# A change to a kernel

A Trainium2 kernel in raw Bass. Each change is traced through the code before it is run; then its result is given, and at the end why.

## The inputs

From the reference program:

~~~python
kernel_name = 'mk_adaln_d1_jaxref_r8_2581e8'
~~~

The reference program's inputs, by name, type and shape:

~~~text
L0_attn_x: float32 [16, 512, 128]
L0_attn_Wq: float32 [128, 128]
L0_attn_bq: float32 [128]
L0_attn_Wk: float32 [128, 128]
L0_attn_bk: float32 [128]
L0_attn_Wv: float32 [128, 128]
L0_attn_bv: float32 [128]
L0_attn_Wo: float32 [128, 128]
L0_attn_bo: float32 [128]
L0_attn_ln_g: float32 [128]
L0_attn_ln_b: float32 [128]
L0_ffn_router_w: float32 [128, 8]
L0_ffn_w_in: float32 [8, 128, 128]
L0_ffn_b_in: float32 [8, 128]
L0_ffn_w_out: float32 [8, 128, 128]
L0_ffn_b_out: float32 [8, 128]
L0_c: float32 [16, 128]
L0_wmod: float32 [128, 768]
~~~

## The kernel

This version passes the check below. Parts that the changes do not touch are left out, as marked.

~~~python
from contextlib import ExitStack
import concourse.bass as bass
from concourse import mybir
F32 = mybir.dt.float32
F32R = mybir.dt.float32r
ALU = mybir.AluOpType
ACT = mybir.ActivationFunctionType
AX = mybir.AxisListType
P = 128
LN_EPS = 1e-5
GATE_MIN = 0.25
HEAD_DIM = 8
DMA = 16
def adaln_block(nc, x, Wq, bq, Wk, bk, Wv, bv, Wo, bo, ln_g, ln_b, router_w, w_in, b_in, w_out, b_out, c, wmod, out, gate_scratch, route_scratch):
    NB, NTOK, C = x.shape
    T = NTOK // P
    NE = router_w.shape[1]
    HEADS = C // HEAD_DIM
    NMOD = wmod.shape[1] // C
    U = 4
    ON_POOL = (1, 3, 5)
    PARTS = 4
    assert C == P and NTOK == 512 and NE == 8 and w_in.shape[2] == P and NMOD == 6
    gb_scratch = nc.dram_tensor("gb_scratch", (NB, P), F32, kind="Internal").ap()
    x_v = x.rearrange("b (p t) c -> b p (t c)", t=T)
    out_v = out.rearrange("b (p t) c -> b p (t c)", t=T)
    with ExitStack() as ctx:
        def sb(name, shape, dt=F32):
            return ctx.enter_context(nc.sbuf_tensor(name, shape, dt))
        def sem(name):
            return ctx.enter_context(nc.semaphore(name))
        ident = sb("ident", [P, P])
# ... lines 33 to 42 left out
        NROW = NE + 3
# ... lines 44 to 47 left out
        bq_bc = sb("bq_bc", [P, P])
        rw = sb("rw", [P, NE])
        win = sb("win", [P, NE, P])
        win_hi = sb("win_hi", [P, NE, P], F32R)
        win_lo = sb("win_lo", [P, NE, P], F32R)
        wout = sb("wout", [P, NE, P])
        bout = sb("bout", [P, P])
        c_sb = sb("c_sb", [NB, P])
        silu_c = sb("silu_c", [NB, P])
        silu_cT = sb("silu_cT", [P, NB])
        wmod_sb = sb("wmod_sb", [P, NMOD, P])
        modT = sb("modT", [P, NB, 4])
        gsign_b = sb("gsign_b", [NB, P])
# ... lines 61 to 119 left out
        lshift = sb("lshift", [P, T, NE])
        elg = sb("elg", [P, T, NE])
        esum = sb("esum", [P, T])
        einv = sb("einv", [P, T])
        chosen = sb("chosen", [P, T, NE])
        echosen = sb("echosen", [P, T, NE])
        gate2 = sb("gate2", [P, T, P])
        gateT = sb("gateT", [P, 2, NTOK])
        gate_bc = sb("gate_bc", [P, 2, NE, NTOK])
        u = sb("u", [P, U, NTOK])
        v = sb("v", [P, U, NTOK])
        yg = sb("yg", [P, T, P])
        pH = ctx.enter_context(nc.psum_tensor("pH", [P, 2, NTOK], F32))
        pC = ctx.enter_context(nc.psum_tensor("pC", [P, NTOK], F32))
        pY = ctx.enter_context(nc.psum_tensor("pY", [P, NTOK], F32))
        pB = ctx.enter_context(nc.psum_tensor("pB", [P, NTOK], F32))
        pQV = ctx.enter_context(nc.psum_tensor("pQV", [P, T, 2, P], F32))
        pA = ctx.enter_context(nc.psum_tensor("pA", [P, NTOK], F32))
        pQV_flat = pQV[:, :, :, :].rearrange("p t w c -> p (t w c)")
        pQT = pQV_flat[:, 0:NTOK]
        pS = pC[:, 0:P]
        pSSQ = pB[:, T * NE:T * NE + T]
        s = {n: sem(n) for n in (
            "x_loaded c_loaded w_loaded rows_loaded bias_loaded experts_loaded const_set const_ready silu_ready tr_silu tr_w tr_rows siluT_ready cols_ready "
            "w_hi_ready attn_w_ready wo_gain_ready bv_ready mm_mod mm_ga prep_mod gate_steps ga_ready gates_stored gates_loaded gb_ready gb_stored gb_loaded "
            "win_hi_ready bout_zero expert_w_ready "
            "st1_done mv1_done ve1_done rstd1_ready nmr1_ready xn1_ready "
            "hT_done modA_ready hhi_ready hlo_ready kT_done kmax_done kbmax_done kshift_ready ek_exp kinv_ready qv_done qb_ready qmax_done qs_ready v_ready "
            "eq_ready qsum_done qinv_ready qn_ready ekT_done ek_ready qT_done qT_ready state_done s1_done s2_done smean_done s_ready out_done "
            "outT_ready sq_ready ssq_done veo_done rstdo_ready xg_ready wog_ready wo_done x1_ready st2_done mv2_done ve2_done rstd2_ready nmr2_ready xn2_ready "
            "modB_ready h2T_done h2hi_ready h2lo_ready logits_done lg_ready top_done top2_done cut_done lshift_ready elg_ready "
            "esum_done einv_done chosen_done gate2_ready gateT_done gateT_ready "
            "row_stored mm1_done gelu_done v_done vp_done mm2_done yg_ready out_ready stored"
        ).split() + [f"part{j}_{half}" for j in range(PARTS) for half in range(2)]}
        def w(eng, name, value):
            if not (isinstance(value, int) and value <= 0):
                eng.wait_ge(s[name], value)
        def weighed(b, e):
            if e < 0:
                b, e = b - 1, e + NE
            mine = [i for i in range(NE) if (i in ON_POOL) == (e in ON_POOL)]
            return "vp_done" if e in ON_POOL else "v_done", len(mine) * b + mine.index(e) + 1
        N_FULL = NB - 4
        def run(eng, step, after={}):
            for b in (-4, -3, -2, -1, 0):
                step(b, b % 2)
                if b in after:
                    after[b]()
            with eng.Fori(1, N_FULL - 2, 2) as i:
                step(i, 1)
                step(i + 1, 0)
            for b in range(N_FULL - 1, NB + 1):
                step(b, b % 2)
        def has(b, stage):
            return not isinstance(b, int) or 0 <= b + stage < NB
        block = ctx.enter_context(nc.Block())
        @block.sync
        def _(sp):
            sp.dma_start(x_all[:, 0, :, :], x_v[0]).then_inc(s["x_loaded"], DMA)
            for j, wt in enumerate((Wq, Wv, Wk, Wo)):
                sp.dma_start(w_nat[:, j, :], wt).then_inc(s["w_loaded"], DMA)
            sp.dma_start(bq_bc[:, :], bq.rearrange("(a n) -> a n", a=1).to_broadcast([P, P])).then_inc(s["bias_loaded"], DMA)
            sp.dma_start(bo_bc[:, :], bo.rearrange("(a n) -> a n", a=1).to_broadcast([NB, P])).then_inc(s["bias_loaded"], DMA)
            sp.dma_start(bv_mask[:, :], bv.rearrange("(a n) -> a n", a=1).to_broadcast([P, P])).then_inc(s["bias_loaded"], DMA)
            def load_experts():
                sp.dma_start(rw[:, :], router_w).then_inc(s["experts_loaded"], DMA)
                sp.dma_start(win[:, :, :], w_in.rearrange("e d h -> d e h")).then_inc(s["experts_loaded"], DMA)
                sp.dma_start(wout[:, :, :], w_out.rearrange("e h d -> h e d")).then_inc(s["experts_loaded"], DMA)
                sp.wait_ge(s["bout_zero"], 1)
                sp.dma_start(bout[0:NE, :], b_out).then_inc(s["experts_loaded"], DMA)
            def spread_mod_gates():
                sp.wait_ge(s["ga_ready"], 3)
                sp.dma_start(gate_scratch, ga_rows[:, :, :].rearrange("b w c -> b (w c)")).then_inc(s["gates_stored"], DMA)
                sp.wait_ge(s["gates_stored"], DMA)
                sp.dma_start(gates[:, :, :, :].rearrange("p b w c -> p (b w c)"),
                             gate_scratch.rearrange("(a b) n -> a (b n)", a=1).to_broadcast([P, NB * 2 * P])).then_inc(s["gates_loaded"], DMA)
            def spread_moe_gates():
                sp.wait_ge(s["gb_ready"], 1)
                sp.dma_start(gb_scratch, gb_rows[:, :]).then_inc(s["gb_stored"], DMA)
                sp.wait_ge(s["gb_stored"], DMA)
                sp.dma_start(gb_bc[:, :, :].rearrange("p b c -> p (b c)"),
                             gb_scratch.rearrange("(a b) n -> a (b n)", a=1).to_broadcast([P, NB * P])).then_inc(s["gb_loaded"], DMA)
            def step(b, par):
                nxt = (par + 1) % 2
                if has(b, 5):
                    sp.wait_ge(s["x_loaded"], DMA * (b + 5))
                    sp.dma_start(x_all[:, b + 5, :, :], x_v[b + 5]).then_inc(s["x_loaded"], DMA)
                if isinstance(b, int) and b == -3:
                    spread_mod_gates()
                if isinstance(b, int) and b == -2:
                    spread_moe_gates()
                if has(b, -1):
                    sp.wait_ge(s["out_ready"], b)
                    sp.dma_start(out_v[b - 1], x_all[:, b - 1, :, :]).then_inc(s["stored"], DMA)
                if has(b, 1):
                    sp.wait_ge(s["gateT_ready"], b + 2)
                    sp.dma_start(route_scratch[nxt], gateT[0:NE, nxt, :]).then_inc(s["row_stored"], DMA)
                    sp.wait_ge(s["row_stored"], DMA * (b + 2))
                    for j in range(PARTS):
                        es = slice(j * NE // PARTS, (j + 1) * NE // PARTS)
                        sp.dma_start(gate_bc[:, nxt, es, :].rearrange("p e n -> p (e n)"),
                                     route_scratch[nxt, es, :].rearrange("(a e) n -> a (e n)", a=1).to_broadcast([P, NE // PARTS * NTOK])
                                     ).then_inc(s[f"part{j}_{nxt}"], DMA)
            run(sp, step, after={-4: load_experts})
            sp.wait_ge(s["stored"], DMA * NB)
        @block.gpsimd
        def _(pool):
            pool.memset(neg_half[:, :], -0.5)
            pool.memset(ones_col[:, :], 1.0)
            pool.memset(ident[:, :], 0.0).then_inc(s["const_set"], 1)
            pool.wait_ge(s["const_set"], 1)
            pool.affine_select(out=ident[:, :], in_=ident[:, :], compare_op=ALU.not_equal, fill=1.0, base=0,
                               pattern=[[-1, P]], channel_multiplier=1).then_inc(s["const_ready"], 1)
            def masks():
                pool.memset(blockmask[:, :], 1.0).then_inc(s["const_set"], 1)
                pool.wait_ge(s["const_set"], 2)
                bm = blockmask[:, :].rearrange("p (h d) -> p h d", d=HEAD_DIM)
                pool.affine_select(out=bm, in_=bm, compare_op=ALU.is_ge, fill=0.0, base=0,
                                   pattern=[[-HEAD_DIM, HEADS], [0, HEAD_DIM]], channel_multiplier=1).then_inc(s["const_set"], 1)
                pool.wait_ge(s["const_set"], 3)
                pool.affine_select(out=bm, in_=bm, compare_op=ALU.is_ge, fill=0.0, base=HEAD_DIM - 1,
                                   pattern=[[HEAD_DIM, HEADS], [0, HEAD_DIM]], channel_multiplier=-1).then_inc(s["const_ready"], 1)
                pool.memset(gate2[:, :, :], 0.0)
                pool.memset(top2[:, :, :], 3.0e38).then_inc(s["const_ready"], 1)
            def expert_parts():
                pool.wait_ge(s["win_hi_ready"], 1)
                pool.tensor_tensor(win_lo[:, :, :], win[:, :, :], win_hi[:, :, :].bitcast(F32), ALU.subtract).then_inc(s["expert_w_ready"], 1)
            def rstd_L(n):
                pool.wait_ge(s["ve1_done"], n + 1)
                w(pool, "xn1_ready", T * n)
                pool.tensor_tensor(rstd1[:, :], ve1[:, :], neg_half[:, :], ALU.pow).then_inc(s["rstd1_ready"], 1)
            def mod_A(n):
                pool.tensor_copy(modA[:, :], modT[:, n, 0:2]).then_inc(s["modA_ready"], 1)
            def mod_B(n, par):
                w(pool, "h2hi_ready", n - 1)
                pool.tensor_copy(modB[:, par, :], modT[:, n, 2:4]).then_inc(s["modB_ready"], 1)
            def gated_const(n):
                pool.tensor_tensor(x_all[:, n, :, :], x_all[:, n, :, :],
                                   gates[:, n, 1, :].unsqueeze(1).to_broadcast([P, T, P]), ALU.add).then_inc(s["xg_ready"], 1)
                pool.tensor_tensor(wog[:, :], wo_gain[:, :], gates[:, n, 0, :], ALU.mult).then_inc(s["wog_ready"], 1)
            def rstd_O(n):
                pool.wait_ge(s["veo_done"], n + 1)
                pool.tensor_tensor(rstd_o[:, :], ve_o[:, :], neg_half[:, :], ALU.pow).then_inc(s["rstdo_ready"], 1)
            def h2_low(n, par):
                pool.wait_ge(s["h2hi_ready"], n + 1)
                pool.tensor_tensor(h2_lo[:, par, :], h2[:, :], h2_hi[:, par, :].bitcast(F32), ALU.subtract).then_inc(s["h2lo_ready"], 1)
            def weigh(b, par, e):
                pool.wait_ge(s["gelu_done"], NE * b + e + 1)
                pool.wait_ge(s[f"part{e * PARTS // NE}_{par}"], DMA // 2 * (b + 2 - par))
                w(pool, "mm2_done", NE * b + e - U + 1)
                pool.tensor_tensor(v[:, e % U, :], u[:, e % U, :], gate_bc[:, par, e, :], ALU.mult).then_inc(s["vp_done"], 1)
            def residual2(b):
                pool.wait_ge(s["yg_ready"], b + 1)
                pool.tensor_tensor(x_all[:, b, :, :], x_all[:, b, :, :], yg[:, :, :], ALU.add).then_inc(s["out_ready"], 1)
            def h_low(n):
                pool.wait_ge(s["hhi_ready"], n + 1)
                pool.tensor_tensor(h_lo[:, :], h[:, :], h_hi[:, :].bitcast(F32), ALU.subtract).then_inc(s["hlo_ready"], 1)
            def rstd_B(n):
                pool.wait_ge(s["ve2_done"], n + 1)
                w(pool, "xn2_ready", T * n)
                pool.tensor_tensor(rstd2[:, :], ve2[:, :], neg_half[:, :], ALU.pow).then_inc(s["rstd2_ready"], 1)
# ... lines 281 to 313 left out
        def _(act):
            act.dma_start(c_sb[:, :], c).then_inc(s["c_loaded"], DMA)
            act.dma_start(wmod_sb[:, :, :], wmod.rearrange("k (j c) -> k j c", j=NMOD)).then_inc(s["c_loaded"], DMA)
            act.dma_start(rows[0:NE, :], b_in).then_inc(s["rows_loaded"], DMA)
            for j, r in enumerate((bk, ln_g, ln_b)):
                act.dma_start(rows[NE + j:NE + j + 1, :], r.rearrange("(a n) -> a n", a=1)).then_inc(s["rows_loaded"], DMA)
            act.wait_ge(s["c_loaded"], DMA * 2)
            act.activation(silu_c[:, :], c_sb[:, :], ACT.Silu).then_inc(s["silu_ready"], 1)
            act.wait_ge(s["tr_w"], 4)
            act.activation(wqv_hi[:, :, :].rearrange("p a c -> p (a c)"), pQT[:, 0:2 * P], ACT.Copy).then_inc(s["w_hi_ready"], 1)
            act.activation(wk_hi[:, :], pQT[:, 2 * P:3 * P], ACT.Copy).then_inc(s["w_hi_ready"], 1)
            act.activation(woT[:, :], pQT[:, 3 * P:4 * P], ACT.Copy).then_inc(s["w_hi_ready"], 1)
            def expert_parts():
                act.wait_ge(s["experts_loaded"], DMA * 4)
                act.activation(win_hi[:, :, :], win[:, :, :], ACT.Copy).then_inc(s["win_hi_ready"], 1)
            def h_evac(n):
                act.wait_ge(s["hT_done"], n + 1)
                act.wait_ge(s["modA_ready"], n + 1)
                act.activation(h[:, :], pA[:, :], ACT.Identity, bias=modA[:, 1:2], scale=modA[:, 0:1])
                act.activation(h_hi[:, :], pA[:, :], ACT.Identity, bias=modA[:, 1:2], scale=modA[:, 0:1]).then_inc(s["hhi_ready"], 1)
            def h2_evac(n, par):
                act.wait_ge(s["h2T_done"], n + 1)
                act.wait_ge(s["modB_ready"], n + 1)
                w(act, "h2lo_ready", n)
                act.activation(h2[:, :], pB[:, :], ACT.Identity, bias=modB[:, par, 1:2], scale=modB[:, par, 0:1])
                act.activation(h2_hi[:, par, :], pB[:, :], ACT.Identity, bias=modB[:, par, 1:2], scale=modB[:, par, 0:1]).then_inc(s["h2hi_ready"], 1)
            def ln1_apply(n):
                act.wait_ge(s["nmr1_ready"], n + 1)
                w(act, "hT_done", n)
                for t in range(T):
                    act.activation(xn1[:, t, :], x_all[:, n, t, :], ACT.Identity, bias=nmr1[:, t:t + 1], scale=rstd1[:, t:t + 1]).then_inc(s["xn1_ready"], 1)
            def ln2_apply(n):
                act.wait_ge(s["nmr2_ready"], n + 1)
                w(act, "h2T_done", n)
                for t in range(T):
                    act.activation(xn2[:, t, :], x_all[:, n, t, :], ACT.Identity, bias=nmr2[:, t:t + 1], scale=rstd2[:, t:t + 1]).then_inc(s["xn2_ready"], 1)
            def exp_k(n):
                act.wait_ge(s["kshift_ready"], n + 1)
                act.activation(ekT[:, :], pA[:, :], ACT.Exp, bias=kshift[:, 0:1], accum_out=ksum[:, :]).then_inc(s["ek_exp"], 1)
            def exp_q(n):
                act.wait_ge(s["qs_ready"], n + 1)
                act.activation(eq[:, :, :], qs[:, :, :], ACT.Exp).then_inc(s["eq_ready"], 1)
            def exp_router(n):
                act.wait_ge(s["lshift_ready"], n + 1)
                act.activation(elg[:, :, :], lshift[:, :, :], ACT.Exp).then_inc(s["elg_ready"], 1)
            def ek_evac(n):
                act.wait_ge(s["ekT_done"], n + 1)
                act.activation(ek[:, :, :].rearrange("p t c -> p (t c)"), pA[:, :], ACT.Copy).then_inc(s["ek_ready"], 1)
            def qT_evac(n):
                act.wait_ge(s["qT_done"], n + 1)
                act.activation(qT[:, :], pQT, ACT.Copy).then_inc(s["qT_ready"], 1)
            def v_evac(n):
                act.wait_ge(s["qb_ready"], n + 1)
                act.activation(v_sb[:, :, :], pQV[:, :, 1, :], ACT.Copy).then_inc(s["v_ready"], 1)
            def outT_evac(n):
                act.wait_ge(s["out_done"], n + 1)
                act.activation(sq[:, :], pC[:, :], ACT.Square).then_inc(s["sq_ready"], 1)
                act.activation(outT[:, :], pC[:, :], ACT.Copy).then_inc(s["outT_ready"], 1)
            def gateT_evac(n, par):
                act.wait_ge(s["gateT_done"], n + 1)
                w(act, "row_stored", DMA * (n - 1))
                w(act, "mm2_done", NE * (n - 2) + 1)
                act.activation(gateT[:, par, :], pB[:, :], ACT.Copy).then_inc(s["gateT_ready"], 1)
            def gelu(b, e):
                act.wait_ge(s["mm1_done"], NE * b + e + 1)
                w(act, *weighed(b, e - U))
                act.activation(u[:, e % U, :], pH[:, e % 2, :], ACT.Gelu_apprx_tanh, bias=cols[:, e:e + 1]).then_inc(s["gelu_done"], 1)
            def step(b, par):
                Y, M, B, A2, A1, L = (has(b, k) for k in range(-1, 5))
                nxt = (par + 1) % 2
# ... lines 384 to 422 left out
        def _(pe):
            mm = pe.matmul
            pe.wait_ge(s["const_ready"], 1)
            pe.wait_ge(s["silu_ready"], 1)
            pe.transpose(pH[:, 0, 0:NB], silu_c[:, :], ident[0:NB, 0:NB]).then_inc(s["tr_silu"], 1)
            pe.wait_ge(s["w_loaded"], DMA * 4)
            for j in range(4):
                pe.transpose(pQT[:, j * P:(j + 1) * P], w_nat[:, j, :], ident[:, :]).then_inc(s["tr_w"], 1)
            pe.wait_ge(s["rows_loaded"], DMA * 4)
            pe.transpose(pC[:, 0:NROW], rows[:, :], ident[0:NROW, 0:NROW]).then_inc(s["tr_rows"], 1)
            pe.wait_ge(s["siluT_ready"], 1)
            for i, j in enumerate((1, 0, 4, 3)):
                m = mm(pB[:, i * NB:(i + 1) * NB], wmod_sb[:, j, :], silu_cT[:, :], start=True, stop=True)
            m.then_inc(s["mm_mod"], 1)
            mm(pY[0:NB, 0:P], silu_cT[:, :], wmod_sb[:, 2, :], start=True, stop=True)
            mm(pY[0:NB, 2 * P:3 * P], silu_cT[:, :], wmod_sb[:, 5, :], start=True, stop=True)
            pe.wait_ge(s["cols_ready"], 2)
            pe.wait_ge(s["w_hi_ready"], 3)
            mm(pY[0:NB, P:2 * P], lnb_bc[:, :], woT[:, :], start=True, stop=True).then_inc(s["mm_ga"], 1)
            pe.wait_ge(s["attn_w_ready"], 2)
            def router_here():
                pe.wait_ge(s["experts_loaded"], DMA * 4)
            def experts_here():
                pe.wait_ge(s["expert_w_ready"], 1)
                pe.wait_ge(s["gb_ready"], 1)
            def hT(n):
                pe.wait_ge(s["xn1_ready"], T * (n + 1))
                w(pe, "ek_ready", n)
                for t in range(T):
                    i = pe.transpose(pA[:, t * P:(t + 1) * P], xn1[:, t, :], ident[:, :])
                i.then_inc(s["hT_done"], 1)
            def kT(n):
                pe.wait_ge(s["hlo_ready"], n + 1)
                mm(pA[:, :], wk_hi[:, :], h_hi[:, :], start=True, stop=False)
                mm(pA[:, :], wk_lo[:, :], h_hi[:, :], start=False, stop=False)
                mm(pA[:, :], wk_hi[:, :], h_lo[:, :], start=False, stop=True).then_inc(s["kT_done"], 1)
            def qv(n):
                w(pe, "qT_ready", n)
                hi = wqv_hi[:, :, :].rearrange("p a c -> p (a c)")
                lo = wqv_lo[:, :, :].rearrange("p a c -> p (a c)")
                for t in range(T):
                    o = pQV[:, t, :, :].rearrange("p a c -> p (a c)")
                    ts = slice(t * P, (t + 1) * P)
                    mm(o, h_hi[:, ts], hi, start=True, stop=False)
                    mm(o, h_hi[:, ts], lo, start=False, stop=False)
                    i = mm(o, h_lo[:, ts], hi, start=False, stop=True)
                i.then_inc(s["qv_done"], 1)
            def ek_back(n):
                pe.wait_ge(s["ek_exp"], n + 1)
                for t in range(T):
                    i = pe.transpose(pA[:, t * P:(t + 1) * P], ekT[:, t * P:(t + 1) * P], ident[:, :])
                i.then_inc(s["ekT_done"], 1)
            def q_turn(n):
                pe.wait_ge(s["v_ready"], n + 1)
                pe.wait_ge(s["qn_ready"], n + 1)
                qf = qn[:, :, :].rearrange("p a d -> p (a d)")
                for t in range(T):
                    i = pe.transpose(pQT[:, t * P:(t + 1) * P], qf[:, t * P:(t + 1) * P], ident[:, :])
                i.then_inc(s["qT_done"], 1)
            def state(n):
                pe.wait_ge(s["v_ready"], n + 1)
                pe.wait_ge(s["ek_ready"], n + 1)
                w(pe, "x1_ready", T * n)
                for t in range(T):
                    i = mm(pS, ek[:, t, :], v_sb[:, t, :], start=(t == 0), stop=(t == T - 1))
                i.then_inc(s["state_done"], 1)
            def attend(n):
                pe.wait_ge(s["s_ready"], n + 1)
                pe.wait_ge(s["qT_ready"], n + 1)
                mm(pC[:, :], s3[:, :], qT[:, :], start=True, stop=True).then_inc(s["out_done"], 1)
            def ssq(n):
                pe.wait_ge(s["sq_ready"], n + 1)
                w(pe, "lg_ready", n)
                w(pe, "top_done", T * n)
                for t in range(T):
                    i = mm(pSSQ[:, t:t + 1], sq[:, t * P:(t + 1) * P], ones_col[:, :], start=True, stop=True)
                i.then_inc(s["ssq_done"], 1)
            def project(n):
                pe.wait_ge(s["outT_ready"], n + 1)
                pe.wait_ge(s["wog_ready"], n + 1)
                for t in range(T):
                    i = mm(pC[:, t * P:(t + 1) * P], outT[:, t * P:(t + 1) * P], wog[:, :], start=True, stop=True)
                i.then_inc(s["wo_done"], 1)
            def h2T(n):
                pe.wait_ge(s["xn2_ready"], T * (n + 1))
                w(pe, "gateT_ready", n)
                for t in range(T):
                    i = pe.transpose(pB[:, t * P:(t + 1) * P], xn2[:, t, :], ident[:, :])
                i.then_inc(s["h2T_done"], 1)
            def logits(n):
                pe.wait_ge(s["h2hi_ready"], n + 1)
                for t in range(T):
                    i = mm(pB[:, t * NE:(t + 1) * NE], h2[:, t * P:(t + 1) * P], rw[:, :], start=True, stop=True)
                i.then_inc(s["logits_done"], 1)
            def gate_turn(n):
                pe.wait_ge(s["gate2_ready"], n + 1)
                w(pe, "veo_done", n + 2 if not isinstance(n, int) else min(n + 2, NB))
                for t in range(T):
                    i = pe.transpose(pB[:, t * P:(t + 1) * P], gate2[:, t, :], ident[:, :])
                i.then_inc(s["gateT_done"], 1)
            def hidden(b, par, e):
                if e == 0:
                    pe.wait_ge(s["h2lo_ready"], b + 1)
                w(pe, "gelu_done", NE * b + e - 1)
                o = pH[:, e % 2, :]
                mm(o, win_hi[:, e, :], h2_hi[:, par, :], start=True, stop=False)
                mm(o, win_lo[:, e, :], h2_hi[:, par, :], start=False, stop=False)
                mm(o, win_hi[:, e, :], h2_lo[:, par, :], start=False, stop=True).then_inc(s["mm1_done"], 1)
            def combine(b, par, e):
                if e == 0:
                    pe.wait_ge(s["gateT_ready"], b + 1)
                    w(pe, "yg_ready", b)
                    for t in range(T):
                        mm(pY[:, t * P:(t + 1) * P], gateT[:, par, t * P:(t + 1) * P], bout[:, :], start=(t == 0), stop=False, skip_group_check=True)
                w(pe, *weighed(b, e))
                for t in range(T):
                    i = mm(pY[:, t * P:(t + 1) * P], v[:, e % U, t * P:(t + 1) * P], wout[:, e, :], start=False, stop=(e == NE - 1), skip_group_check=True)
                i.then_inc(s["mm2_done"], 1)
            def step(b, par):
                Y, M, B, A2, A1, L = (has(b, k) for k in range(-1, 5))
                nxt = (par + 1) % 2
# ... lines 544 to 589 left out
                    combine(b, par, 4)
                if A1:
                    q_turn(b + 3)
            run(pe, step, after={-2: router_here, -1: experts_here})
        @block.vector
        def _(dve):
            dve.memset(bout[:, :], 0.0).then_inc(s["bout_zero"], 1)
            pmod = pB[:, 0:4 * NB].rearrange("p (i b) -> p i b", b=NB)
            def hold_gate(sign, mag, src, dst, done):
                dve.tensor_scalar(sign, src, 0.0, 2.0, ALU.is_ge, ALU.mult)
                dve.tensor_copy(mag, src).then_inc(s["gate_steps"], 1)
                hold_gate.count += 1
                dve.wait_ge(s["gate_steps"], hold_gate.count)
                dve.scalar_tensor_tensor(out=mag, in0=mag, scalar=-1.0, in1=src, op0=ALU.mult, op1=ALU.max).then_inc(s["gate_steps"], 1)
                hold_gate.count += 1
                dve.wait_ge(s["gate_steps"], hold_gate.count)
                dve.tensor_scalar(mag, mag, GATE_MIN, None, ALU.max).then_inc(s["gate_steps"], 1)
                hold_gate.count += 1
                dve.wait_ge(s["gate_steps"], hold_gate.count)
                dve.scalar_tensor_tensor(out=dst, in0=sign, scalar=-1.0, in1=mag, op0=ALU.add, op1=ALU.mult).then_inc(s[done], 1)
            hold_gate.count = 0
            def attention_parts():
                dve.wait_ge(s["tr_silu"], 1)
                dve.tensor_copy(silu_cT[:, :], pH[:, 0, 0:NB]).then_inc(s["siluT_ready"], 1)
                dve.wait_ge(s["tr_rows"], 1)
                dve.tensor_copy(cols[:, :], pC[:, 0:NROW]).then_inc(s["cols_ready"], 1)
                dve.wait_ge(s["cols_ready"], 1)
                dve.tensor_copy(lnb_bc[:, :], cols[:, NE + 2:NE + 3].to_broadcast([P, NB])).then_inc(s["cols_ready"], 1)
                dve.wait_ge(s["mm_mod"], 1)
                for i, plus in enumerate((1.0, 0.0, 1.0, 0.0)):
                    dve.tensor_scalar(modT[:, :, i], pmod[:, i, :], plus, None, ALU.add).then_inc(s["prep_mod"], 1)
                dve.wait_ge(s["w_hi_ready"], 3)
                dve.tensor_tensor(wqv_lo[:, :, :].rearrange("p a c -> p (a c)"), pQT[:, 0:2 * P],
                                  wqv_hi[:, :, :].rearrange("p a c -> p (a c)").bitcast(F32), ALU.subtract).then_inc(s["attn_w_ready"], 1)
                dve.tensor_tensor(wk_lo[:, :], pQT[:, 2 * P:3 * P], wk_hi[:, :].bitcast(F32), ALU.subtract).then_inc(s["attn_w_ready"], 1)
                dve.wait_ge(s["bias_loaded"], DMA * 3)
                dve.tensor_scalar(wo_gain[:, :], woT[:, :], cols[:, NE + 1:NE + 2], None, ALU.mult).then_inc(s["wo_gain_ready"], 1)
                dve.wait_ge(s["mm_ga"], 1)
                hold_gate(gsign_a[:, :], gabs_a[:, :], pY[0:NB, 0:P], ga_rows[:, 0, :], "ga_ready")
                dve.tensor_tensor(attn_const[:, :], pY[0:NB, P:2 * P], bo_bc[:, :], ALU.add).then_inc(s["ga_ready"], 1)
                dve.wait_ge(s["ga_ready"], 2)
                dve.tensor_tensor(ga_rows[:, 1, :], ga_rows[:, 0, :], attn_const[:, :], ALU.mult).then_inc(s["ga_ready"], 1)
            def state_parts():
                dve.wait_ge(s["const_ready"], 3)
                dve.tensor_tensor(bv_mask[:, :], bv_mask[:, :], blockmask[:, :], ALU.mult).then_inc(s["bv_ready"], 1)
                hold_gate(gsign_b[:, :], gabs_b[:, :], pY[0:NB, 2 * P:3 * P], gb_rows[:, :], "gb_ready")
                dve.wait_ge(s["bv_ready"], 1)
            def x_here(n):
                dve.wait_ge(s["x_loaded"], DMA * (n + 1))
            def ln1_stats(n):
                for t in range(T):
                    dve.bn_stats(st1[:, t, :], x_all[:, n, t, :]).then_inc(s["st1_done"], 1)
            def ln1_stats_here(n):
                dve.wait_ge(s["st1_done"], T * n + T)
            def ln1_var(n):
                for t in range(T):
                    dve.bn_aggr(mv1[:, t, :], st1[:, t, :]).then_inc(s["mv1_done"], 1)
                dve.wait_ge(s["mv1_done"], T * n + T)
                dve.tensor_scalar(ve1[:, :], mv1[:, :, 1], LN_EPS, None, ALU.add).then_inc(s["ve1_done"], 1)
            def ln1_offset(n):
                dve.wait_ge(s["rstd1_ready"], n + 1)
                w(dve, "xn1_ready", T * n)
                dve.scalar_tensor_tensor(out=nmr1[:, :], in0=mv1[:, :, 0], scalar=-1.0, in1=rstd1[:, :],
                                         op0=ALU.mult, op1=ALU.mult).then_inc(s["nmr1_ready"], 1)
            def k_max(n):
                dve.wait_ge(s["kT_done"], n + 1)
                dve.tensor_reduce(kmax[:, :], pA[:, :], AX.X, ALU.max).then_inc(s["kmax_done"], 1)
                dve.wait_ge(s["kmax_done"], n + 1)
                dve.tensor_tensor(kbmax[:, :], kmax[:, :], cols[:, NE:NE + 1], ALU.add).then_inc(s["kbmax_done"], 1)
                dve.wait_ge(s["kbmax_done"], n + 1)
                dve.tensor_tensor(kshift[:, :], cols[:, NE:NE + 1], kbmax[:, :], ALU.subtract).then_inc(s["kshift_ready"], 1)
            def q_bias(n):
                dve.wait_ge(s["qv_done"], n + 1)
                dve.tensor_tensor(qs[:, :, :].rearrange("p (t h) d -> p t (h d)", t=T), pQV[:, :, 0, :],
                                  bq_bc[:, :].unsqueeze(1).to_broadcast([P, T, P]), ALU.add).then_inc(s["qb_ready"], 1)
            def q_max(n):
                dve.wait_ge(s["qb_ready"], n + 1)
                dve.tensor_reduce(qmax[:, :], qs[:, :, :], AX.X, ALU.max).then_inc(s["qmax_done"], 1)
            def q_shift(n):
                dve.wait_ge(s["qmax_done"], n + 1)
                dve.tensor_tensor(qs[:, :, :], qs[:, :, :], qmax[:, :].unsqueeze(2).to_broadcast([P, T * HEADS, HEAD_DIM]),
                                  ALU.subtract).then_inc(s["qs_ready"], 1)
            def q_sum(n):
                dve.wait_ge(s["eq_ready"], n + 1)
                dve.tensor_reduce(qsum[:, :], eq[:, :, :], AX.X, ALU.add).then_inc(s["qsum_done"], 1)
                dve.wait_ge(s["qsum_done"], n + 1)
                dve.reciprocal(qinv[:, :], qsum[:, :]).then_inc(s["qinv_ready"], 1)
            def q_norm(n):
                dve.wait_ge(s["qinv_ready"], n + 1)
                dve.tensor_tensor(qn[:, :, :], eq[:, :, :], qinv[:, :].unsqueeze(2).to_broadcast([P, T * HEADS, HEAD_DIM]),
                                   ALU.mult).then_inc(s["qn_ready"], 1)
            def k_inv(n):
                dve.wait_ge(s["ek_exp"], n + 1)
                dve.reciprocal(kinv[:, :], ksum[:, :]).then_inc(s["kinv_ready"], 1)
            def state_out(n):
                dve.wait_ge(s["state_done"], n + 1)
                dve.wait_ge(s["kinv_ready"], n + 1)
                dve.scalar_tensor_tensor(out=s1[:, :], in0=pS, scalar=kinv[:, 0:1], in1=blockmask[:, :],
                                         op0=ALU.mult, op1=ALU.mult).then_inc(s["s1_done"], 1)
                dve.wait_ge(s["s1_done"], n + 1)
                dve.scalar_tensor_tensor(out=s2[:, :], in0=s1[:, :], scalar=1.0, in1=bv_mask[:, :], op0=ALU.mult, op1=ALU.add,
                                         accum_out=srow[:, :]).then_inc(s["s2_done"], 1)
                dve.wait_ge(s["s2_done"], n + 1)
                dve.tensor_scalar(smean[:, :], srow[:, :], -1.0 / C, None, ALU.mult).then_inc(s["smean_done"], 1)
                dve.wait_ge(s["smean_done"], n + 1)
                dve.tensor_scalar(s3[:, :], s2[:, :], smean[:, 0:1], None, ALU.add).then_inc(s["s_ready"], 1)
            def out_var(n):
                dve.wait_ge(s["ssq_done"], n + 1)
                dve.tensor_scalar(ve_o[:, :], pSSQ, 1.0 / C, LN_EPS, ALU.mult, ALU.add).then_inc(s["veo_done"], 1)
            def residual1(n):
                dve.wait_ge(s["wo_done"], n + 1)
                dve.wait_ge(s["rstdo_ready"], n + 1)
                dve.wait_ge(s["xg_ready"], n + 1)
                for t in range(T):
                    dve.scalar_tensor_tensor(out=x_all[:, n, t, :], in0=pC[:, t * P:(t + 1) * P], scalar=rstd_o[:, t:t + 1],
                                             in1=x_all[:, n, t, :], op0=ALU.mult, op1=ALU.add).then_inc(s["x1_ready"], 1)
            def x1_here(n):
                dve.wait_ge(s["x1_ready"], T * n + T)
            def ln2_stats(n):
                for t in range(T):
                    dve.bn_stats(st2[:, t, :], x_all[:, n, t, :]).then_inc(s["st2_done"], 1)
            def ln2_stats_here(n):
                dve.wait_ge(s["st2_done"], T * n + T)
            def ln2_var(n):
                for t in range(T):
                    dve.bn_aggr(mv2[:, t, :], st2[:, t, :]).then_inc(s["mv2_done"], 1)
                dve.wait_ge(s["mv2_done"], T * n + T)
                dve.tensor_scalar(ve2[:, :], mv2[:, :, 1], LN_EPS, None, ALU.add).then_inc(s["ve2_done"], 1)
            def ln2_offset(n):
                dve.wait_ge(s["rstd2_ready"], n + 1)
                w(dve, "xn2_ready", T * n)
                dve.scalar_tensor_tensor(out=nmr2[:, :], in0=mv2[:, :, 0], scalar=-1.0, in1=rstd2[:, :],
                                         op0=ALU.mult, op1=ALU.mult).then_inc(s["nmr2_ready"], 1)
            def route(n):
                dve.wait_ge(s["logits_done"], n + 1)
                dve.tensor_copy(lg[:, :, :].rearrange("p t e -> p (t e)"), pB[:, 0:T * NE]).then_inc(s["lg_ready"], 1)
                for t in range(T):
                    dve.max(top[:, t, :], pB[:, t * NE:(t + 1) * NE]).then_inc(s["top_done"], 1)
                dve.wait_ge(s["top_done"], T * n + T)
                dve.tensor_copy(top2[:, :, 0:2], top[:, :, 0:2]).then_inc(s["top2_done"], 1)
                dve.wait_ge(s["lg_ready"], n + 1)
                dve.wait_ge(s["top2_done"], n + 1)
                dve.tensor_tensor(lshift[:, :, :], lg[:, :, :], top[:, :, 0:1].to_broadcast([P, T, NE]),
                                  ALU.subtract).then_inc(s["lshift_ready"], 1)
                for t in range(T):
                    dve.match_replace(lg_cut[:, t, :], top2[:, t, :], lg[:, t, :], -3.0e38).then_inc(s["cut_done"], 1)
            def gates_out(n):
                dve.wait_ge(s["cut_done"], T * n + T)
                dve.tensor_tensor(chosen[:, :, :], lg[:, :, :], lg_cut[:, :, :], ALU.not_equal).then_inc(s["chosen_done"], 1)
                dve.wait_ge(s["elg_ready"], n + 1)
                dve.tensor_reduce(esum[:, :], elg[:, :, :], AX.X, ALU.add).then_inc(s["esum_done"], 1)
                dve.wait_ge(s["chosen_done"], n + 1)
                dve.tensor_tensor(echosen[:, :, :], elg[:, :, :], chosen[:, :, :], ALU.mult)
                dve.wait_ge(s["esum_done"], n + 1)
                dve.reciprocal(einv[:, :], esum[:, :]).then_inc(s["einv_done"], 1)
                dve.wait_ge(s["einv_done"], n + 1)
                w(dve, "gateT_done", n)
                dve.tensor_tensor(gate2[:, :, 0:NE], echosen[:, :, :], einv[:, :].unsqueeze(2).to_broadcast([P, T, NE]),
                                  ALU.mult).then_inc(s["gate2_ready"], 1)
            def weigh(b, par, e):
                dve.wait_ge(s["gelu_done"], NE * b + e + 1)
                dve.wait_ge(s[f"part{e * PARTS // NE}_{par}"], DMA // 2 * (b + 2 - par))
                w(dve, "mm2_done", NE * b + e - U + 1)
                dve.tensor_tensor(v[:, e % U, :], u[:, e % U, :], gate_bc[:, par, e, :], ALU.mult).then_inc(s["v_done"], 1)
            def y_gated(b):
                dve.wait_ge(s["mm2_done"], NE * (b + 1))
                w(dve, "out_ready", b)
                dve.tensor_tensor(yg[:, :, :], pY[:, :].rearrange("p (t c) -> p t c", t=T),
                                  gb_bc[:, b, :].unsqueeze(1).to_broadcast([P, T, P]), ALU.mult).then_inc(s["yg_ready"], 1)
            def step(b, par):
                Y, M, B, A2, A1, L = (has(b, k) for k in range(-1, 5))
# ... lines 761 to 802 left out
                    ln2_stats(b + 2)
                    ln2_stats_here(b + 2)
                if A1:
                    k_inv(b + 3)
                if A2:
                    ln2_var(b + 2)
                if M:
                    weigh(b, par, 6)
                if A2:
                    ln2_offset(b + 2)
            def moe_gates_here():
                dve.wait_ge(s["gb_loaded"], DMA)
            run(dve, step, after={-4: attention_parts, -3: state_parts, 0: moe_gates_here})
_INS = ["L0_attn_x", "L0_attn_Wq", "L0_attn_bq", "L0_attn_Wk", "L0_attn_bk", "L0_attn_Wv", "L0_attn_bv", "L0_attn_Wo",
        "L0_attn_bo", "L0_attn_ln_g", "L0_attn_ln_b", "L0_ffn_router_w", "L0_ffn_w_in", "L0_ffn_b_in", "L0_ffn_w_out",
        "L0_ffn_b_out", "L0_c", "L0_wmod"]
def kernel(**inputs):
    import numpy as np
    import concourse.bacc as bacc
# ... lines 822 to 824 left out
    for name in _INS:
        a = np.ascontiguousarray(inputs[name])
        arrays[f"in_{name}"] = a
        args.append(nc.dram_tensor(f"in_{name}", a.shape, mybir.dt.from_np(a.dtype), kind="ExternalInput").ap())
    x_shape = arrays["in_L0_attn_x"].shape
    out = nc.dram_tensor("out", x_shape, F32, kind="ExternalOutput").ap()
    gate_scratch = nc.dram_tensor("gate_scratch", (x_shape[0], 2 * P), F32, kind="Internal").ap()
    route_scratch = nc.dram_tensor("route_scratch", (2, arrays["in_L0_ffn_router_w"].shape[1], 4 * P), F32, kind="Internal").ap()
# ... lines 833 to 836 left out
~~~

## The check

Each version is built for the chip and then run in the instruction-level simulator with its race detector on. The run must end, and the outputs must be finite and agree with the reference within bounds. A version can fail by a data race, a semaphore race, a deadlock, NaN or inf, wrong values, a read of memory that it has not written, or a refusal by the build. The simulator fills memory that was never written with NaN and refuses most reads of bytes that still belong to an earlier tile. The race detector takes semaphore waits and drains, with what follows from them, as order. Queue order serves between TensorE's matmuls and transposes, except in the row-tile case below; on another engine it does not order a compute instruction's write after an earlier compute instruction's read, whatever the distance. It also counts as data races, when nothing orders them, two engines on one PSUM bank and 32-partition quadrant, reads included; two matmuls from different row tiles of one tiling mode into one bank and quadrant; and two Pool instructions in which different Q7 cores both read or both write the same 16 partitions, the cores being counted from each operand's start partition. A wait on an engine's compute instruction covers its earlier compute instructions. Most reads of SBUF or PSUM bytes last written under another tensor's name are refused, padding included.

## Change 1, to the kernel above

~~~diff
--- before.py
+++ after.py
@@ -51,7 +51,14 @@
         win_hi = sb("win_hi", [P, NE, P], F32R)
         win_lo = sb("win_lo", [P, NE, P], F32R)
         wout = sb("wout", [P, NE, P])
-        bout = sb("bout", [P, P])
+        bout_ld = sb("bout_ld", [P, P])
+        bout_hi = sb("bout_hi", [P, P], F32R)
+        bout_part = sb("bout_part", [P, P])
+        bout_rows = sb("bout_rows", [P, P])
+        bout = sb("bout", [P, T, P], F32R)
+        low_row = sb("low_row", [P, 1])
+        high_row = sb("high_row", [P, 1])
+        row_chunk = sb("row_chunk", [P, T])
         c_sb = sb("c_sb", [NB, P])
         silu_c = sb("silu_c", [NB, P])
         silu_cT = sb("silu_cT", [P, NB])
@@ -123,8 +130,9 @@
         einv = sb("einv", [P, T])
         chosen = sb("chosen", [P, T, NE])
         echosen = sb("echosen", [P, T, NE])
-        gate2 = sb("gate2", [P, T, P])
-        gateT = sb("gateT", [P, 2, NTOK])
+        gate2 = sb("gate2", [P, T, 4, NE])
+        gateT = sb("gateT", [P, 2, P])
+        gateT_r = sb("gateT_r", [P, 2, P], F32R)
         gate_bc = sb("gate_bc", [P, 2, NE, NTOK])
         u = sb("u", [P, U, NTOK])
         v = sb("v", [P, U, NTOK])
@@ -138,17 +146,18 @@
         pQV_flat = pQV[:, :, :, :].rearrange("p t w c -> p (t w c)")
         pQT = pQV_flat[:, 0:NTOK]
         pS = pC[:, 0:P]
+        pGT = pB[:, P:2 * P]
         pSSQ = pB[:, T * NE:T * NE + T]
         s = {n: sem(n) for n in (
-            "x_loaded c_loaded w_loaded rows_loaded bias_loaded experts_loaded const_set const_ready silu_ready tr_silu tr_w tr_rows siluT_ready cols_ready "
+            "x_loaded c_loaded w_loaded rows_loaded bias_loaded experts_loaded bout_loaded const_set const_ready silu_ready tr_silu tr_w tr_rows siluT_ready cols_ready "
             "w_hi_ready attn_w_ready wo_gain_ready bv_ready mm_mod mm_ga prep_mod gate_steps ga_ready gates_stored gates_loaded gb_ready gb_stored gb_loaded "
-            "win_hi_ready bout_zero expert_w_ready "
+            "win_hi_ready bout_steps bout_ready expert_w_ready "
             "st1_done mv1_done ve1_done rstd1_ready nmr1_ready xn1_ready "
             "hT_done modA_ready hhi_ready hlo_ready kT_done kmax_done kbmax_done kshift_ready ek_exp kinv_ready qv_done qb_ready qmax_done qs_ready v_ready "
             "eq_ready qsum_done qinv_ready qn_ready ekT_done ek_ready qT_done qT_ready state_done s1_done s2_done smean_done s_ready out_done "
             "outT_ready sq_ready ssq_done veo_done rstdo_ready xg_ready wog_ready wo_done x1_ready st2_done mv2_done ve2_done rstd2_ready nmr2_ready xn2_ready "
             "modB_ready h2T_done h2hi_ready h2lo_ready logits_done lg_ready top_done top2_done cut_done lshift_ready elg_ready "
-            "esum_done einv_done chosen_done gate2_ready gateT_done gateT_ready "
+            "esum_done einv_done chosen_done gate_done ghi_done gate2_ready gateT_done gateT_ready gateTr_ready "
             "row_stored mm1_done gelu_done v_done vp_done mm2_done yg_ready out_ready stored"
         ).split() + [f"part{j}_{half}" for j in range(PARTS) for half in range(2)]}
         def w(eng, name, value):
@@ -185,8 +194,8 @@
                 sp.dma_start(rw[:, :], router_w).then_inc(s["experts_loaded"], DMA)
                 sp.dma_start(win[:, :, :], w_in.rearrange("e d h -> d e h")).then_inc(s["experts_loaded"], DMA)
                 sp.dma_start(wout[:, :, :], w_out.rearrange("e h d -> h e d")).then_inc(s["experts_loaded"], DMA)
-                sp.wait_ge(s["bout_zero"], 1)
-                sp.dma_start(bout[0:NE, :], b_out).then_inc(s["experts_loaded"], DMA)
+                for row in range(0, P, NE):
+                    sp.dma_start(bout_ld[row:row + NE, :], b_out).then_inc(s["bout_loaded"], DMA)
             def spread_mod_gates():
                 sp.wait_ge(s["ga_ready"], 3)
                 sp.dma_start(gate_scratch, ga_rows[:, :, :].rearrange("b w c -> b (w c)")).then_inc(s["gates_stored"], DMA)
@@ -213,8 +222,9 @@
                     sp.dma_start(out_v[b - 1], x_all[:, b - 1, :, :]).then_inc(s["stored"], DMA)
                 if has(b, 1):
                     sp.wait_ge(s["gateT_ready"], b + 2)
-                    sp.dma_start(route_scratch[nxt], gateT[0:NE, nxt, :]).then_inc(s["row_stored"], DMA)
-                    sp.wait_ge(s["row_stored"], DMA * (b + 2))
+                    for t in range(T):
+                        sp.dma_start(route_scratch[nxt, :, t * P:(t + 1) * P], gateT[t * 4 * NE:t * 4 * NE + NE, nxt, :]).then_inc(s["row_stored"], DMA)
+                    sp.wait_ge(s["row_stored"], T * DMA * (b + 2))
                     for j in range(PARTS):
                         es = slice(j * NE // PARTS, (j + 1) * NE // PARTS)
                         sp.dma_start(gate_bc[:, nxt, es, :].rearrange("p e n -> p (e n)"),
@@ -239,7 +249,6 @@
                 pool.wait_ge(s["const_set"], 3)
                 pool.affine_select(out=bm, in_=bm, compare_op=ALU.is_ge, fill=0.0, base=HEAD_DIM - 1,
                                    pattern=[[HEAD_DIM, HEADS], [0, HEAD_DIM]], channel_multiplier=-1).then_inc(s["const_ready"], 1)
-                pool.memset(gate2[:, :, :], 0.0)
                 pool.memset(top2[:, :, :], 3.0e38).then_inc(s["const_ready"], 1)
             def expert_parts():
                 pool.wait_ge(s["win_hi_ready"], 1)
@@ -324,7 +333,7 @@
             act.activation(wk_hi[:, :], pQT[:, 2 * P:3 * P], ACT.Copy).then_inc(s["w_hi_ready"], 1)
             act.activation(woT[:, :], pQT[:, 3 * P:4 * P], ACT.Copy).then_inc(s["w_hi_ready"], 1)
             def expert_parts():
-                act.wait_ge(s["experts_loaded"], DMA * 4)
+                act.wait_ge(s["experts_loaded"], DMA * 3)
                 act.activation(win_hi[:, :, :], win[:, :, :], ACT.Copy).then_inc(s["win_hi_ready"], 1)
             def h_evac(n):
                 act.wait_ge(s["hT_done"], n + 1)
@@ -371,9 +380,8 @@
                 act.activation(outT[:, :], pC[:, :], ACT.Copy).then_inc(s["outT_ready"], 1)
             def gateT_evac(n, par):
                 act.wait_ge(s["gateT_done"], n + 1)
-                w(act, "row_stored", DMA * (n - 1))
-                w(act, "mm2_done", NE * (n - 2) + 1)
-                act.activation(gateT[:, par, :], pB[:, :], ACT.Copy).then_inc(s["gateT_ready"], 1)
+                w(act, "row_stored", T * DMA * (n - 1))
+                act.activation(gateT[:, par, :], pGT, ACT.Copy).then_inc(s["gateT_ready"], 1)
             def gelu(b, e):
                 act.wait_ge(s["mm1_done"], NE * b + e + 1)
                 w(act, *weighed(b, e - U))
@@ -441,10 +449,11 @@
             mm(pY[0:NB, P:2 * P], lnb_bc[:, :], woT[:, :], start=True, stop=True).then_inc(s["mm_ga"], 1)
             pe.wait_ge(s["attn_w_ready"], 2)
             def router_here():
-                pe.wait_ge(s["experts_loaded"], DMA * 4)
+                pe.wait_ge(s["experts_loaded"], DMA * 3)
             def experts_here():
                 pe.wait_ge(s["expert_w_ready"], 1)
                 pe.wait_ge(s["gb_ready"], 1)
+                pe.wait_ge(s["bout_ready"], 1)
             def hT(n):
                 pe.wait_ge(s["xn1_ready"], T * (n + 1))
                 w(pe, "ek_ready", n)
@@ -506,6 +515,7 @@
             def h2T(n):
                 pe.wait_ge(s["xn2_ready"], T * (n + 1))
                 w(pe, "gateT_ready", n)
+                w(pe, "gateTr_ready", n)
                 for t in range(T):
                     i = pe.transpose(pB[:, t * P:(t + 1) * P], xn2[:, t, :], ident[:, :])
                 i.then_inc(s["h2T_done"], 1)
@@ -517,9 +527,7 @@
             def gate_turn(n):
                 pe.wait_ge(s["gate2_ready"], n + 1)
                 w(pe, "veo_done", n + 2 if not isinstance(n, int) else min(n + 2, NB))
-                for t in range(T):
-                    i = pe.transpose(pB[:, t * P:(t + 1) * P], gate2[:, t, :], ident[:, :])
-                i.then_inc(s["gateT_done"], 1)
+                pe.transpose(pGT, gate2[:, :, :, :].rearrange("p t k e -> p (t k e)"), ident[:, :]).then_inc(s["gateT_done"], 1)
             def hidden(b, par, e):
                 if e == 0:
                     pe.wait_ge(s["h2lo_ready"], b + 1)
@@ -530,10 +538,9 @@
                 mm(o, win_hi[:, e, :], h2_lo[:, par, :], start=False, stop=True).then_inc(s["mm1_done"], 1)
             def combine(b, par, e):
                 if e == 0:
-                    pe.wait_ge(s["gateT_ready"], b + 1)
+                    pe.wait_ge(s["gateTr_ready"], b + 1)
                     w(pe, "yg_ready", b)
-                    for t in range(T):
-                        mm(pY[:, t * P:(t + 1) * P], gateT[:, par, t * P:(t + 1) * P], bout[:, :], start=(t == 0), stop=False, skip_group_check=True)
+                    mm(pY[:, :], gateT_r[:, par, :], bout[:, :, :].rearrange("p t c -> p (t c)"), start=True, stop=False, skip_group_check=True)
                 w(pe, *weighed(b, e))
                 for t in range(T):
                     i = mm(pY[:, t * P:(t + 1) * P], v[:, e % U, t * P:(t + 1) * P], wout[:, e, :], start=False, stop=(e == NE - 1), skip_group_check=True)
@@ -593,7 +600,6 @@
             run(pe, step, after={-2: router_here, -1: experts_here})
         @block.vector
         def _(dve):
-            dve.memset(bout[:, :], 0.0).then_inc(s["bout_zero"], 1)
             pmod = pB[:, 0:4 * NB].rearrange("p (i b) -> p i b", b=NB)
             def hold_gate(sign, mag, src, dst, done):
                 dve.tensor_scalar(sign, src, 0.0, 2.0, ALU.is_ge, ALU.mult)
@@ -632,8 +638,26 @@
             def state_parts():
                 dve.wait_ge(s["const_ready"], 3)
                 dve.tensor_tensor(bv_mask[:, :], bv_mask[:, :], blockmask[:, :], ALU.mult).then_inc(s["bv_ready"], 1)
+                parity = ident[:, :].rearrange("p (a w e) -> p w a e", w=2, e=NE)
+                dve.tensor_reduce(high_row[:, :], parity[:, 0, :, :], AX.XY, ALU.add)
+                dve.tensor_reduce(low_row[:, :], parity[:, 1, :, :], AX.XY, ALU.add)
+                dve.tensor_reduce(row_chunk[:, :], ident[:, :].rearrange("p (t k) -> p t k", t=T), AX.X, ALU.add)
                 hold_gate(gsign_b[:, :], gabs_b[:, :], pY[0:NB, 2 * P:3 * P], gb_rows[:, :], "gb_ready")
                 dve.wait_ge(s["bv_ready"], 1)
+            def expert_parts():
+                dve.wait_ge(s["bout_loaded"], DMA * P // NE)
+                dve.tensor_copy(bout_hi[:, :], bout_ld[:, :]).then_inc(s["bout_steps"], 1)
+                dve.wait_ge(s["bout_steps"], 1)
+                dve.tensor_tensor(bout_part[:, :], bout_ld[:, :], bout_hi[:, :].bitcast(F32), ALU.subtract).then_inc(s["bout_steps"], 1)
+                dve.wait_ge(s["bout_steps"], 2)
+                dve.tensor_scalar(bout_part[:, :], bout_part[:, :], low_row[:, 0:1], None, ALU.mult).then_inc(s["bout_steps"], 1)
+                dve.wait_ge(s["bout_steps"], 3)
+                dve.scalar_tensor_tensor(out=bout_rows[:, :], in0=bout_hi[:, :].bitcast(F32), scalar=high_row[:, 0:1],
+                                         in1=bout_part[:, :], op0=ALU.mult, op1=ALU.add).then_inc(s["bout_steps"], 1)
+                dve.wait_ge(s["bout_steps"], 4)
+                for t in range(T):
+                    i = dve.tensor_scalar(bout[:, t, :], bout_rows[:, :], row_chunk[:, t:t + 1], None, ALU.mult)
+                i.then_inc(s["bout_ready"], 1)
             def x_here(n):
                 dve.wait_ge(s["x_loaded"], DMA * (n + 1))
             def ln1_stats(n):
@@ -744,8 +768,17 @@
                 dve.reciprocal(einv[:, :], esum[:, :]).then_inc(s["einv_done"], 1)
                 dve.wait_ge(s["einv_done"], n + 1)
                 w(dve, "gateT_done", n)
-                dve.tensor_tensor(gate2[:, :, 0:NE], echosen[:, :, :], einv[:, :].unsqueeze(2).to_broadcast([P, T, NE]),
-                                  ALU.mult).then_inc(s["gate2_ready"], 1)
+                dve.tensor_tensor(gate2[:, :, 0, :], echosen[:, :, :], einv[:, :].unsqueeze(2).to_broadcast([P, T, NE]),
+                                  ALU.mult).then_inc(s["gate_done"], 1)
+                dve.wait_ge(s["gate_done"], n + 1)
+                dve.tensor_copy(gate2[:, :, 1, :].bitcast(F32R), gate2[:, :, 0, :]).then_inc(s["ghi_done"], 1)
+                dve.wait_ge(s["ghi_done"], n + 1)
+                twice = lambda k: gate2[:, :, k, :].unsqueeze(2).to_broadcast([P, T, 2, NE])
+                dve.tensor_tensor(gate2[:, :, 2:4, :], twice(0), twice(1), ALU.subtract).then_inc(s["gate2_ready"], 1)
+            def gates_turned(n, par):
+                dve.wait_ge(s["gateT_done"], n + 1)
+                w(dve, "mm2_done", NE * (n - 2) + 1)
+                dve.tensor_copy(gateT_r[:, par, :], pGT).then_inc(s["gateTr_ready"], 1)
             def weigh(b, par, e):
                 dve.wait_ge(s["gelu_done"], NE * b + e + 1)
                 dve.wait_ge(s[f"part{e * PARTS // NE}_{par}"], DMA // 2 * (b + 2 - par))
@@ -806,13 +839,15 @@
                     k_inv(b + 3)
                 if A2:
                     ln2_var(b + 2)
+                if B:
+                    gates_turned(b + 1, nxt)
                 if M:
                     weigh(b, par, 6)
                 if A2:
                     ln2_offset(b + 2)
             def moe_gates_here():
                 dve.wait_ge(s["gb_loaded"], DMA)
-            run(dve, step, after={-4: attention_parts, -3: state_parts, 0: moe_gates_here})
+            run(dve, step, after={-4: attention_parts, -3: state_parts, -2: expert_parts, 0: moe_gates_here})
 _INS = ["L0_attn_x", "L0_attn_Wq", "L0_attn_bq", "L0_attn_Wk", "L0_attn_bk", "L0_attn_Wv", "L0_attn_bv", "L0_attn_Wo",
         "L0_attn_bo", "L0_attn_ln_g", "L0_attn_ln_b", "L0_ffn_router_w", "L0_ffn_w_in", "L0_ffn_b_in", "L0_ffn_w_out",
         "L0_ffn_b_out", "L0_c", "L0_wmod"]
~~~

### Trace

1. The hunks, in order.
- SBUF: `bout` becomes [P,T,P] F32R; new `bout_ld`, `bout_hi`, `bout_part`, `bout_rows`, `low_row`, `high_row`, `row_chunk`.
- `gate2` becomes [P,4,4,8], `gateT` [P,2,128]; new `gateT_r`.
- `pGT = pB[:, P:2 * P]`; semaphores `bout_loaded`, `bout_steps`, `bout_ready`, `gate_done`, `ghi_done`, `gateTr_ready` added, `bout_zero` removed.
- SP `load_experts`: 16 loads of `b_out` into `bout_ld`; `experts_loaded` gets three DMAs.
- SP step: four stores per batch to `route_scratch`; `row_stored` counts 64 per batch.
- Pool: the memset of `gate2` goes.
- ACT `expert_parts`: waits for 48.
- ACT `gateT_evac`: reads `pGT`, drops the `mm2_done` wait.
- PE: `router_here` waits for 48; `experts_here` waits on `bout_ready`; `h2T` waits on `gateTr_ready`; `gate_turn` is one transpose; `combine` uses one bias matmul into `pY`.
- DVE: the memset of `bout` goes; three reductions of `ident`; new `expert_parts`; three-step `gate2`; new `gates_turned`, called in the step; new hook at -2.

2. Who touches `pB`, and how large is it? `pB` is `[P, NTOK]` fp32, 512 × 4 = 2048 bytes per partition, one bank. `pGT` is columns 128 to 255 on all 128 partitions, so all four quadrants. The writer is `pe.transpose(pGT, ...).then_inc(s["gateT_done"], 1)`. Before the change there was one reader after it, `gateT_evac` on ACT. Now there are two: `act.activation(gateT[:, par, :], pGT, ACT.Copy)` and `dve.tensor_copy(gateT_r[:, par, :], pGT)`.

3. Does a wait order these two reads? For batch n = 0, ACT waits `gateT_done >= 1`; `w(act, "row_stored", 64 * (0 - 1))` is negative and skipped. DVE waits `gateT_done >= 1`; `w(dve, "mm2_done", 8 * (0 - 2) + 1)` is -15 and skipped. Both are released by the same increment. For n = 3: ACT waits `gateT_done >= 4` and `row_stored >= 128` (stores of batches 0 and 1); DVE waits `gateT_done >= 4` and `mm2_done >= 9` (first combine of batch 1). Each concerns older batches. Neither function waits on the other's semaphore (`gateT_ready`, `gateTr_ready`).

4. Could an order follow indirectly? DVE before ACT would need ACT to wait on something after `gateTr_ready` n+1. Its waiters are `h2T(n + 1)` and `combine(n, par, 0)`. `h2T(n + 1)` also waits `gateT_ready >= n + 1`, so ACT cannot be behind it. `combine(n, 0)` belongs to the next step, and SP needs `gateT_ready` before it can spread the gates that `weigh(n, ...)` uses. ACT before DVE would need a DVE wait, ahead of `gates_turned(b + 1, nxt)`, that follows `gateT_evac(b + 1)`. In the printed tail the call follows `ln2_stats(b + 2)`, `k_inv(b + 3)` and `ln2_var(b + 2)`. The waits there are `st2_done`, `mv2_done` (DVE's own) and `ek_exp >= b + 4`. The last would cover the ACT copy only if `exp_k(b + 3)` stands after `gateT_evac(b + 1)` in ACT's step, and `k_inv` is skipped when A1 is false. For the last batches, b + 3 ≥ NB, that link is absent; for n = NB - 1 (b = NB - 2) A2 is false as well, and only unseen calls precede it in the step.

5. The step bodies of ACT, PE and most of DVE are left out, so a chain through an earlier `weigh(b, par, e)` and its `gelu_done` wait cannot be read off. Such a chain needs `gateT_evac(b + 1)` placed before `gelu(b, e)` on ACT for an e weighed on DVE ahead of the new call; the printed tail puts `weigh(b, par, 6)` after it, not before. For n = 0 (b = -1) M is false, no `weigh` runs, and the `ek_exp` link and `x1_ready`-side waits remain among the candidates. On the printed lines the two reads are unordered. The Trainium skill, page "PSUM — Partial Sum Buffer", states that a ScalarE read and a VectorE read on one bank and quadrant collide even though neither writes, and the check counts this as a data race.

6. Later writers of `pB` against the new DVE read. `h2T(n + 1)` gains `w(pe, "gateTr_ready", n)`; with argument n + 1 it waits for n + 1, the count after `gates_turned(n)`. That closes it. `logits(n + 1)` comes behind `h2hi_ready`, hence behind `h2T`. `ssq(n + 2)` waits `lg_ready >= n + 2`, which follows `logits(n + 1)`. `gate_turn(n)` waits `veo_done >= n + 2`, so `out_var(n + 1)` has read `pSSQ` before the transpose. No further conflict in this bank.

7. `gateT_r` reuse. `gates_turned(2, 0)` overwrites the half that `combine(0, 0, 0)` read; it waits `mm2_done >= 1`, incremented by the last matmul of that call. Matmuls complete in program order, so the bias matmul is covered. `gateT` is no longer read by PE, so dropping `mm2_done` on ACT loses nothing; `row_stored >= 64 * (n - 1)` covers the stores of n - 2. SP waits for the full `64 * (b + 2)` before going on, so the counts are whole.

8. The masks. `ident` is covered by `const_ready >= 3`. `high_row[p]` is 1 for even p // 8, `low_row[p]` for odd, `row_chunk[p, t]` is 1 for p // 32 = t. The reductions carry no increment, but `hold_gate` follows with `dve.wait_ge(s["gate_steps"], ...)` on later DVE instructions, which covers them before `expert_parts` uses them. `bout_loaded` waits 16 × 128 // 8 = 256, all 16 DMAs, covering every row of `bout_ld`. `bout_steps` 1 to 4 chain the rest; PE waits on `bout_ready`.

9. Values. Row p = 32t + 8k + e of `gateT_r` holds slot k of `gate2`: g, g_hi, g_lo, g_lo. `bout_rows` holds b_hi, b_lo, b_hi, b_lo for k = 0..3. The product sums g·b_hi + g_hi·b_lo + g_lo·b_hi + g_lo·b_lo, with k = 0 rounded to g_hi by the F32R copy, which totals g·b. `row_chunk` keeps chunk t in columns 128t onward, so `pY[p, t*128 + c]` is as before. The output is 512 columns, one bank, with one `start=True`. The store `gateT[32t:32t + 8]` picks slot 0.

10. `gate2` without the memset: slots 0, 1 and 2:4 are all written before `gate2_ready`, chained by `gate_done` and `ghi_done`, and `w(dve, "gateT_done", n)` guards the overwrite. `const_ready` still reaches 3 through the `top2` memset. On the F32R view as an output of an F32 tensor, the Trainium skill does not say whether the build accepts it; a small risk of refusal remains. SBUF changes by about +4 KiB - 3.5 KiB per partition, too little to sum.

11. Weighing. The counts, the initialisation and the arithmetic close. What stays open is step 3: ACT and DVE both read `pGT` in bank `pB` after the same `gateT_done` increment, with no printed wait between them, first at batch 0. The forecast is a PSUM bank conflict reported as a data race; a build refusal over F32R is a distant second.

Verdict before the run: it fails with a data race (chance of passing: 17 in 100).

### Result

The version failed with a data race.

~~~text
PsumBankConflict: PSUM bank conflict (core 0): DVE READ(pB) and the earlier Activation READ(pB) both use PSUM bank 4, partitions 0-31, and nothing orders them: the earlier instruction is Activation instruction #58 and engine DVE is only synchronized with Activation instructions through #52.
Prior Instruction I-743 : ACT Activation wait:S[gateT_done]>=1 out=[dt.float32@gateT_set:[[256, 128], [1, 128]]] in=[dt.float32@pB_set+128:[[512, 128], [1, 128]], 0, 1, 0] func=ActivationFunctionType.Copy  update:S[gateT_ready]++1
Current Instruction I-2932 : DVE TensorCopy wait:S[gateT_done]>=1 out=[dt.float32r@gateT_r_set:[[256, 128], [1, 128]]] in=[dt.float32@pB_set+128:[[512, 128], [1, 128]]]  update:S[gateTr_ready]++1
~~~

## Trying a fix

Step 3 found this fault. ACT's `gateT_evac(0)`, instruction #58, and DVE's `gates_turned(0, 0)` both wait only `gateT_done` >= 1 and read `pGT` in bank 4. DVE is synchronized through #52 only. One read must wait for the other's increment.

~~~diff
--- before.py
+++ after.py
@@ -777,5 +777,5 @@
                 dve.tensor_tensor(gate2[:, :, 2:4, :], twice(0), twice(1), ALU.subtract).then_inc(s["gate2_ready"], 1)
             def gates_turned(n, par):
-                dve.wait_ge(s["gateT_done"], n + 1)
+                dve.wait_ge(s["gateT_ready"], n + 1)
                 w(dve, "mm2_done", NE * (n - 2) + 1)
                 dve.tensor_copy(gateT_r[:, par, :], pGT).then_inc(s["gateTr_ready"], 1)
~~~

`gateT_ready` at n + 1 follows the ACT copy, which itself waited for the transpose, so both orders close. The risk is a deadlock if ACT's copy needs later DVE work such as `weigh(b, par, 6)` or `ln2_offset`. At batch 0 the message names the ACT read as the earlier one, so it likely needs neither there; the left-out steady steps and a hidden second fault keep some doubt. Chance of passing: 82 in 100.

The patched version passed the check.

The run confirms that ordering DVE's copy after ACT's clears the race, and that the wait does not deadlock, which the forecast could only call likely because ACT's step is left out. It was not run on a chip. The patch cures the fault and keeps the whole change. It gives up DVE's independence of ACT's queue position and `row_stored` wait. The PE wait on `gateTr_ready` in `h2T` still guards the DVE read. No run tested the other hunks alone.

## Why change 1 failed

The rule that decides the case is in the check and in the Trainium skill, page "PSUM — Partial Sum Buffer": two engines on one bank and quadrant collide, reads included, so a shared wait on the producer is not enough. Before the change these lines were protected because ACT was the only reader of the bank between the `gate_turn` transpose and `gateT_ready`. That page measured an error status and wrong read data, so on a chip the run would be at risk of both whenever the copies overlap (not run).

The trace in hindsight. Steps 2 and 3 decided it and hold. One count in step 10 is false, without bearing on the verdict: per partition the change adds 4632 bytes (3584 + 24 for the bias tensors and masks, 1024 for `gateT_r`) and gives up 4608 (1536 from `gate2`, 3072 from `gateT`), not about 4 KiB and 3.5 KiB. Steps 4 and 5 rested on left-out step bodies; the message settles that doubt at batch 0, where no wait, the `ek_exp` link included, ordered DVE behind the ACT copy. The F32R doubt of step 10 is settled for the build. The patched version keeps every line that steps 6 to 10 rest on except the `gateT_done` wait in `gates_turned`, and its pass supports their semaphore counts and value arithmetic in the simulator.

To carry over. When a change adds a reader of a PSUM tensor on a second engine, check that a wait orders it against the existing reader of that bank and quadrant. Both waiting on the producer's semaphore orders neither against the other.
